# A change to a kernel

A Trainium2 kernel in raw Bass. Each change is traced through the code before it is run; then its result is given, and at the end why.

## The inputs

From the reference program:

~~~python
kernel_name = 'mk_perceiver_d4_seqx_r8_0d1e4b'
~~~

The reference program's inputs, by name, type and shape:

~~~text
x: float32 [16, 64, 256]
ctx_2048: float32 [16, 128, 256]
mask_BxS2_bf1: bool [16, 128]
mask_1xSxS2_ff0: float32 [1, 64, 128]
L0_xattn_Wq: float32 [256, 256]
L0_xattn_bq: float32 [256]
L0_xattn_Wkv: float32 [256, 512]
L0_xattn_bkv: float32 [512]
L0_xattn_Wp: float32 [256, 256]
L0_xattn_bp: float32 [256]
L0_attn_W_Q: float32 [16, 256, 128]
L0_attn_W_K: float32 [16, 256, 128]
L0_attn_W_V: float32 [16, 256, 128]
L0_attn_W_O: float32 [16, 128, 256]
L0_attn_b_Q: float32 [16, 128]
L0_attn_b_K: float32 [16, 128]
L0_attn_b_V: float32 [16, 128]
L0_attn_b_O: float32 [256]
L0_ffn_SU_ug: float32 [256]
L0_ffn_SU_dp: float32 [1024]
L0_ffn_Wscale_ug: float32 [2048]
L0_ffn_Wscale_dp: float32 [256]
L0_ffn_W_up: float32 [1024, 256]
L0_ffn_W_gate: float32 [1024, 256]
L0_ffn_W_down: float32 [256, 1024]
L1_xattn_Wq: float32 [256, 256]
L1_xattn_Wk: float32 [256, 64]
L1_xattn_Wv: float32 [256, 64]
L1_xattn_Wo: float32 [256, 256]
L1_attn_W_in: float32 [256, 1216]
L1_attn_W_out: float32 [512, 256]
L1_attn_dt_bias: float32 [64]
L1_attn_A_log: float32 [64]
L1_attn_D_param: float32 [64]
L1_attn_B_bias: float32 [64, 64]
L1_attn_C_bias: float32 [64, 64]
L1_attn_rope_freqs: float32 [64, 32]
L1_attn_norm_w: float32 [512]
L1_ffn_w_gate: float32 [1024, 256]
L1_ffn_w_up: float32 [1024, 256]
L1_ffn_w_down: float32 [256, 1024]
L2_xattn_Wq: float32 [256, 2048]
L2_xattn_bq: float32 [2048]
L2_xattn_Wk: float32 [256, 512]
L2_xattn_bk: float32 [512]
L2_xattn_Wv: float32 [256, 512]
L2_xattn_bv: float32 [512]
L2_xattn_Wo: float32 [2048, 256]
L2_xattn_qn_w: float32 [128]
L2_xattn_kn_w: float32 [128]
L2_attn_qkv_w: float32 [16, 48]
L2_attn_conv_w0: float32 [8, 1, 3, 3]
L2_attn_conv_b0: float32 [8]
L2_attn_conv_w1: float32 [8, 1, 3, 3]
L2_attn_conv_b1: float32 [8]
L2_attn_proj_w: float32 [16, 16]
L2_attn_proj_b: float32 [16]
L2_attn_ln_w: float32 [16]
L2_attn_ln_b: float32 [16]
L2_ffn_gate_w: float32 [8, 256]
L2_ffn_w1: float32 [8, 352, 256]
L2_ffn_w2: float32 [8, 256, 176]
L3_xattn_ln_w: float32 [256]
L3_xattn_ln_b: float32 [256]
L3_xattn_wq: float32 [2048, 256]
L3_xattn_wq_scale: float32 []
L3_xattn_q_in_scale: float32 [256]
L3_xattn_wqx: float32 [2048, 256]
L3_xattn_wqx_scale: float32 []
L3_xattn_qx_in_scale: float32 [256]
L3_xattn_wk: float32 [1024, 256]
L3_xattn_wk_scale: float32 []
L3_xattn_k_in_scale: float32 [256]
L3_xattn_wv: float32 [1024, 256]
L3_xattn_wv_scale: float32 []
L3_xattn_v_in_scale: float32 [256]
L3_xattn_w_kv_x: float32 [2048, 256]
L3_xattn_qln_w: float32 [128]
L3_xattn_qln_b: float32 [128]
L3_xattn_kln_w: float32 [128]
L3_xattn_kln_b: float32 [128]
L3_xattn_qxln_w: float32 [128]
L3_xattn_qxln_b: float32 [128]
L3_xattn_kxln_w: float32 [128]
L3_xattn_kxln_b: float32 [128]
L3_xattn_wproj: float32 [256, 4096]
L3_xattn_proj_w_scale: float32 []
L3_xattn_proj_in_scale: float32 []
L3_xattn_proj_smooth: float32 [4096]
L3_attn_Wq: float32 [2, 256, 256]
L3_attn_Wk: float32 [2, 256, 256]
L3_attn_Wv: float32 [2, 256, 256]
L3_attn_Wg: float32 [2, 256, 256]
L3_attn_Wo: float32 [2, 256, 256]
L3_attn_gn_gamma: float32 [2, 256]
L3_attn_gn_beta: float32 [2, 256]
L3_attn_W1: float32 [2, 256, 1024]
L3_attn_b1: float32 [2, 1024]
L3_attn_W2: float32 [2, 1024, 256]
L3_attn_b2: float32 [2, 256]
L3_attn_ln_gamma: float32 [256]
L3_attn_ln_beta: float32 [256]
L3_ffn_ln1_w: float32 [256]
L3_ffn_ln2_w: float32 [256]
L3_ffn_kv_d_w: float32 [256, 64]
L3_ffn_q_d_w: float32 [256, 64]
L3_ffn_k_u_w: float32 [64, 128]
L3_ffn_v_u_w: float32 [64, 256]
L3_ffn_q_u_w: float32 [64, 128]
L3_ffn_rope_k_w: float32 [256, 128]
L3_ffn_rope_q_w: float32 [64, 128]
L3_ffn_o_w: float32 [256, 256]
L3_ffn_sh_gate: float32 [256, 128]
L3_ffn_sh_up: float32 [256, 128]
L3_ffn_sh_down: float32 [128, 256]
L3_ffn_r_gate: float32 [7, 256, 128]
L3_ffn_r_up: float32 [7, 256, 128]
L3_ffn_r_down: float32 [7, 128, 256]
L3_ffn_router_w: float32 [256, 7]
L3_ffn_router_b: float32 [7]
~~~

## The kernel

This version passes the check below. Parts that the changes do not touch are left out, as marked.

~~~python
from contextlib import ExitStack
import numpy as np
import concourse.bass as bass
from concourse import mybir
F32 = mybir.dt.float32
BF16 = mybir.dt.bfloat16
ALU = mybir.AluOpType
ACT = mybir.ActivationFunctionType
AX_X = mybir.AxisListType.X
P = 128
B, S, D = 16, 64, 256
SC = 128
TILES = B * S // P
# ... lines 14 to 16 left out
    def __init__(self, sem, n=1, primed=False):
        self.sem, self.n, self.base = sem, n, n if primed else 0
    def value(self, t=0, k=None):
        return t * self.n + (self.base + (self.n if k is None else k))
class Order:
    def __init__(self, eng, sem, t=0):
        self.eng, self.sem, self.own, self.t, self.n, self.seen, self.last = eng, sem, t, t, 0, {}, sem
    def up(self, signal=None):
        if signal is None:
            self.n += 1
            self.last = self.sem
        else:
            self.seen[signal] = self.seen.get(signal, 0) + 1
            self.last = signal.sem
        return self.last
    def at(self, signal=None):
        return self.own * STEPS + self.n if signal is None else signal.value(self.t, self.seen[signal])
# ... lines 34 to 39 left out
    going, done = list(programs), object()
# ... lines 41 to 48 left out
def whole(program):
    for _ in program:
        pass
# ... lines 52 to 59 left out
class Layer:
    def __init__(self, nc, env, name):
        self.nc, self.env, self.name = nc, env, name
# ... lines 63 to 70 left out
        self.order = {e: self.sem(f"{e}_order") for e in ("pe", "dve", "act", "pool")}
# ... lines 72 to 77 left out
    def sb(self, name, shape, dt=F32):
        return self.ctx.enter_context(self.nc.sbuf_tensor(f"{self.name}{self.tag}_{name}", shape, dt))
    def banks(self, n):
        return [self.ctx.enter_context(self.nc.psum_tensor(f"{self.name}{self.tag}_bank{i}", [P, 512], F32)) for i in range(n)]
    def psum(self, name, shape, dt=F32):
        return self.ctx.enter_context(self.nc.psum_tensor(f"{self.name}{self.tag}_{name}", shape, dt))
# ... lines 84 to 88 left out
    def sig(self, name, n=1, primed=False):
        return Signal(self.sem(name), n, primed)
# ... lines 91 to 98 left out
def tile_of(x, t):
    return x[:, bass.ds(t, 1), :].rearrange("p a d -> p (a d)")
def flat(ap):
    return ap.rearrange("p a d -> p (a d)")
class Norm:
    def __init__(self, L, name, eps, centred=True, primed=False):
        self.L, self.eps = L, eps
# ... lines 106 to 112 left out
    def vector(self, o, x):
        v = self.L.nc.vector
        if self.sq is None:
            v.bn_stats(self.stats[:], x).then_inc(o.up(), 1)
            o.eng.wait_ge(o.sem, o.at())
            o.eng.sem_inc(o.up(), 1)
            v.bn_aggr(self.mv[:], self.stats[:]).then_inc(o.up(self.have_var), 1)
            o.eng.wait_ge(self.have_var.sem, o.at(self.have_var))
            yield
            o.eng.wait_ge(self.have_rstd.sem, self.have_rstd.value(o.t))
            v.tensor_scalar(self.y[:], x, self.mv[:, 0:1], self.rstd[:], ALU.subtract, ALU.mult).then_inc(o.up(self.normed), 1)
            o.eng.wait_ge(self.normed.sem, o.at(self.normed))
        else:
            v.tensor_tensor(self.sq[:], x, x, ALU.mult).then_inc(o.up(), 1)
            o.eng.wait_ge(o.sem, o.at())
            v.reduce_sum(self.mv[:, 0:1], self.sq[:], AX_X).then_inc(o.up(), 1)
            o.eng.wait_ge(o.sem, o.at())
            v.tensor_scalar(self.mv[:, 1:2], self.mv[:, 0:1], 1.0 / D, None, ALU.mult).then_inc(o.up(self.have_var), 1)
            o.eng.wait_ge(self.have_var.sem, o.at(self.have_var))
            yield
            o.eng.wait_ge(self.have_rstd.sem, self.have_rstd.value(o.t))
            v.tensor_scalar(self.y[:], x, self.rstd[:], None, ALU.mult).then_inc(o.up(self.normed), 1)
            o.eng.wait_ge(self.normed.sem, o.at(self.normed))
# ... lines 136 to 149 left out
    def scalar(self, o, bank, scale=None, bias=None):
# ... lines 151 to 164 left out
        ins = nc.tensor.matmul(out, wT(c), rhs(c), start=start and n == 0, stop=stop and n == chunks - 1)
# ... lines 166 to 168 left out
        ins = nc.tensor.matmul(out, wT(c), rhs(c), start=start and c == 0, stop=stop and c == chunks - 1)
# ... lines 170 to 186 left out
    def __init__(self, L, name, keys, hd, scale, banks, q, k, v, mask=None, o_bias=None, o_factor=None, meanwhile=None, e=None, pb=None, pt=None, oT=None):
        self.L, self.keys, self.hd, self.scale, self.banks = L, keys, hd, scale, banks
# ... lines 189 to 228 left out
        for half in range(2):
# ... lines 230 to 264 left out
        for half in range(2):
# ... lines 266 to 338 left out
class NormedHeads:
    def __init__(self, L, name, normed, plain, eps, centred, banks, scratch, scales=None):
        self.L, self.normed, self.plain, self.eps, self.centred, self.banks = L, normed, plain, eps, centred, banks
        self.n, self.scales = 4 * len(normed), scales
        sb = lambda x, *shape: L.sb(f"{name}_{x}", [P, self.n, *shape])
# ... lines 344 to 346 left out
        N = len(normed)
# ... lines 348 to 368 left out
        for u, (_, scale, dst) in enumerate(self.plain):
# ... lines 370 to 381 left out
        for u, (_, weight, bias, dst) in enumerate(self.normed):
# ... lines 383 to 398 left out
        first, second = self.stats[:, :, 1:3], self.stats[:, :, 4:6]
# ... lines 400 to 436 left out
    def __init__(self, L, name, experts, inner, xT, w_in, w_out, banks, y_bank, iota, fixed=0, factor=1.0):
        self.L, self.E, self.I, self.xT, self.w_in, self.w_out = L, experts, inner, xT, w_in, w_out
# ... lines 439 to 451 left out
        self.y_ps = L.sig(f"{name}_y_ps")
# ... lines 453 to 508 left out
    def vector(self, o):
        v, I = self.L.nc.vector, self.I
        for e in range(self.E + 2):
            yield
            if e >= self.E:
                continue
            o.eng.wait_ge(self.silu.sem, self.silu.value(o.t, e + 1))
            v.scalar_tensor_tensor(out=self.act[:, e % 2, :], in0=self.hb[e % 2][:, I:2 * I], scalar=self.cw[:, e:e + 1], in1=self.sg[:, e % 2, :],
                                     op0=ALU.mult, op1=ALU.mult).then_inc(o.up(self.act_ready), 1)
class HeadPhase:
    def __init__(self, L, name, banks, fills, rows, dst, weight, bias, eps, centred=True, scale=None):
        self.L, self.banks, self.fills, self.rows, self.dst = L, banks, fills, rows, dst
        self.weight, self.bias, self.eps, self.centred, self.scale = weight, bias, eps, centred, scale
        sb = lambda x, *shape: L.sb(f"{name}_{x}", [P, 8, *shape])
# ... lines 523 to 563 left out
        last = o.up(None if self.centred or self.scale is not None else self.have_rstd)
# ... lines 565 to 586 left out
    def __init__(self, L, name, banks, fills, dst, scale=None, primed=False):
        self.L, self.banks, self.fills, self.dst, self.scale = L, banks, fills, dst, scale
# ... lines 589 to 599 left out
    def __init__(self, L, name, keys, scale, s_bank, t_bank, q, k, v, e, pb, pt, oT, mask=None, o_bias=None, o_factor=None, primed=False):
        self.L, self.keys, self.scale, self.s_bank, self.t_bank = L, keys, scale, s_bank, t_bank
# ... lines 602 to 628 left out
    def mix(self, pe, t, half):
        pe.wait_ge(self.pT_ready.sem, self.pT_ready.value(t, half + 1))
        if half:
            pe.wait_ge(self.out_taken.sem, self.out_taken.value(t, half))
        for h in range(8):
            out = self.s_bank[h // 4][:, (h % 4) * P:(h % 4 + 1) * P]
            if self.keys == S:
                ins = self.L.nc.tensor.matmul(out, self.v(half * 8 + h, 0), self.pt[:, h, :], start=True, stop=True)
            else:
                for b in range(2):
                    ins = self.L.nc.tensor.matmul(out[:, b * S:(b + 1) * S], self.v(half * 8 + h, b), self.pt[:, h, b * S:(b + 1) * S], start=True, stop=True)
        ins.then_inc(self.out_ps.sem, 1)
# ... lines 641 to 643 left out
        self.L.nc.scalar.activation(e, e, ACT.Exp, scale=1.0 if self.mask is not None else self.scale).then_inc(o.up(self.exped), 1)
# ... lines 645 to 662 left out
    def weigh(self, o, g):
        v = self.L.nc.vector
        o.eng.wait_ge(self.exped.sem, self.exped.value(o.t, g + 1))
        e = self.e[:, g, :, :]
        v.reduce_sum(self.sum[:, g, :], e, AX_X).then_inc(o.up(), 1)
        o.eng.wait_ge(o.sem, o.at())
        v.reciprocal(self.inv[:, g, :], self.sum[:, g, :]).then_inc(o.up(), 1)
        o.eng.wait_ge(o.sem, o.at())
        inv = self.inv[:, g, :].unsqueeze(2).broadcast_to([P, self.gh, self.keys])
        if self.keys == S:
            for b in range(2):
                r = slice(b * S, (b + 1) * S)
                v.tensor_tensor(self.pb[r, :, r], e[r], inv[r], ALU.mult).then_inc(o.up(self.probs if b else None), 1)
        else:
            v.tensor_tensor(self.pb[:, g * 8:(g + 1) * 8, :], e, inv, ALU.mult).then_inc(o.up(self.probs), 1)
# ... lines 678 to 685 left out
def l0_xattn(nc, env):
    H, HD, SLOT = 16, 16, 64
    HP = H // 2
# ... lines 689 to 693 left out
    with Layer(nc, env, "l0x") as L:
# ... lines 695 to 717 left out
        norm = Norm(L, "ln", 1e-5)
# ... lines 719 to 732 left out
        out_ps, o_ready, oT_ps, oT_taken, y_ps, tile_done = (L.sig(n) for n in ("out_ps", "o_ready", "oT_ps", "oT_taken", "y_ps", "tile_done"))
# ... lines 734 to 741 left out
        def _(pe):
# ... lines 743 to 747 left out
            mm = nc.tensor.matmul
# ... lines 749 to 806 left out
            def mix(t, h, before):
                if h == 0 and before:
                    pe.wait_ge(o_ready.sem, o_ready.value(t - 1))
                for j in range(KT):
                    if j % (KT // 2) == 0:
                        pe.wait_ge(pT_taken.sem, pT_taken.value(t, 2 * h + 1 + j // (KT // 2)))
                    ins = mm(o_ps[:, h * HD:(h + 1) * HD], pt[:, h % 2, j * P:(j + 1) * P], vv[:, j, h * HD:(h + 1) * HD], start=j == 0, stop=j == KT - 1)
                if h == H - 1:
                    ins.then_inc(out_ps.sem, 1)
# ... lines 816 to 862 left out
            last = TILES - 1
# ... lines 864 to 988 left out
        def _(dve):
# ... lines 990 to 1089 left out
            def tile_steps(o, t, before):
# ... lines 1091 to 1094 left out
                for i in range(H):
# ... lines 1096 to 1108 left out
                    if i == H // 2 - 3:
                        o.t = t + 1
                        normalising = norm.vector(o, tile_of(env.x, t + 1))
# ... lines 1112 to 1136 left out
def l0_attn(nc, env):
    H = 16
    with Layer(nc, env, "l0a") as L:
# ... lines 1140 to 1143 left out
        bank = L.banks(8)
        def one_of_two(n, bank):
# ... lines 1146 to 1156 left out
            y_ps, tile_done = L.sig("y_ps"), L.sig("tile_done")
            def tensor_program(pe, t):
# ... lines 1159 to 1161 left out
                for u in range(12):
                    units.before_fill(pe, t, u)
                    i, kind = u // 3, u % 3
# ... lines 1165 to 1197 left out
            def vector_program(dve, t):
# ... lines 1199 to 1203 left out
                for u in range(12):
                    if kinds[u] == "qk":
                        dve.wait_ge(units.filled.sem, units.filled.value(t, u + 1))
                        dst, bias = (qT, bq) if u % 3 == 0 else (kT, bk)
# ... lines 1208 to 1250 left out
def l0_ffn(nc, env):
# ... lines 1252 to 1254 left out
    with Layer(nc, env, "l0f") as L:
# ... lines 1256 to 1263 left out
        bank = L.banks(8)
        wd_turned, wd_ready = L.sig("wd_turned", 4), L.sig("wd_ready")
        def one_of_two(n, bank):
# ... lines 1267 to 1274 left out
            y_ps, tile_done = L.sig("y_ps"), L.sig("tile_done")
# ... lines 1276 to 1389 left out
def l1_xattn(nc, env):
    H, HD, KV = 16, 16, 4
    NEG = -3.4028234663852886e38
    with Layer(nc, env, "l1x") as L:
# ... lines 1394 to 1398 left out
        bank = L.banks(8)
        def one_of_two(n, bank):
            L.tag = str(n)
            order = L.orders()
            bias = L.sb("bias", [P, H, SC])
# ... lines 1404 to 1413 left out
            y_ps, tile_done = L.sig("y_ps"), L.sig("tile_done")
            def tensor_program(pe, t):
# ... lines 1416 to 1433 left out
                project(nc, bank[2][:, 0:D], lambda c: att.oT[:, c, :], lambda c: wo[:, c, :], DC).then_inc(y_ps.sem, 1)
            def scalar_program(act, t):
# ... lines 1436 to 1439 left out
                nc.scalar.activation(flat(kT[:]), bank[1][:], ACT.Copy).then_inc(o.up(), 1)
                nc.scalar.activation(flat(vv[:]), bank[2][:, 0:P], ACT.Copy).then_inc(o.up(kv_ready), 1)
# ... lines 1442 to 1447 left out
            def gpsimd_program(pool, t):
                o = Order(pool, order["pool"], t)
                yield from norm.pool(o)
                nc.gpsimd.tensor_tensor(bias[:], alibi[:], neg[:, bass.ds(t * 2 + n, 1), :].broadcast_to([P, H, SC]), ALU.add).then_inc(o.up(bias_ready), 1)
# ... lines 1452 to 1454 left out
            def vector_program(dve, t):
                v = nc.vector
                o = Order(dve, order["dve"], t)
                xt = tile_of(env.x, t * 2 + n)
# ... lines 1459 to 1461 left out
                for c in range(DC):
                    v.tensor_tensor(qT[:, 8 * c:8 * c + 8, :], bank[0][:, c * P:(c + 1) * P].unsqueeze(1).broadcast_to([P, 8, P]),
                                      own[:].unsqueeze(2).broadcast_to([P, 8, P]), ALU.mult).then_inc(o.up(q_ready if c else None), 1)
# ... lines 1465 to 1467 left out
                dve.wait_ge(y_ps.sem, y_ps.value(t))
# ... lines 1469 to 1501 left out
        def _(dve):
# ... lines 1503 to 1505 left out
            v.tensor_scalar(flat(neg[:]), flat(key_mask[:]), -1.0, -NEG, ALU.add, ALU.mult).then_inc(s.up(neg_ready), 1)
# ... lines 1507 to 1509 left out
def l1_attn(nc, env):
    H, HP, N = 64, 8, 64
    NG = H // 4
    INNER = H * HP
    TWO_PI = 2.0 * float(np.pi)
    MAGIC = 1.5 * 2.0 ** 23
    with Layer(nc, env, "l1a") as L:
        w_in, w_out = L.sb("w_in", [P, DC, 2 * INNER + 3 * N]), L.sb("w_out", [P, INNER // P, D])
        dt_bias, a_log, d_param = L.sb("dt_bias", [P, H]), L.sb("a_log", [P, H]), L.sb("d_param", [P, H])
        bc_bias = L.sb("bc_bias", [P, 4, NG])
        freqs, norm_w = L.sb("freqs", [H, NG, P]), L.sb("norm_w", [P, INNER // P])
        tri, upto, after = L.sb("tri", [P, P]), L.sb("upto", [P, S]), L.sb("after", [P, P])
        zs, xh, u, dx = (L.sb(n, [P, INNER]) for n in ("silu_z", "xh", "u", "dx"))
        y0, ay, ex, dt, dta = (L.sb(n, [P, H]) for n in ("dt_raw", "dt_abs", "dt_exp", "dt", "dt_a"))
        sq, ss, rs = L.sb("bc_sq", [P, 2, N]), L.sb("bc_ss", [P, 2]), L.sb("bc_rstd", [P, 2])
        bcx = L.sb("bc_spread", [P, 4, 4, 32])
        vt = L.sb("vt", [P, 4, P])
        cum = L.sb("cum", [H, P])
        turn, frac, cs, sn = (L.sb(n, [P, NG * P]) for n in ("turn", "frac", "cos", "sin"))
        v1 = [L.sb(f"v1_{i}", [P, NG, P]) for i in range(2)]
        v2 = [L.sb(f"v2_{i}", [P, NG, P]) for i in range(2)]
        r1 = [L.sb(f"r1_{i}", [P, NG, P]) for i in range(2)]
# ... lines 1532 to 1537 stand in the diff
        sig = L.sig
# ... lines 1539 to 1569 stand in the diff
            for dst, name in ((w_in, "W_in"), (dt_bias, "dt_bias"), (a_log, "A_log"), (d_param, "D_param"), (bc_bias, "bc_bias"), (freqs, "freqs"),
                              (norm_w, "norm_w"), (tri, "tri"), (upto, "upto"), (after, "after"), (w_out, "W_out")):
                sp.dma_start(dst[:], d["L1_attn_" + name]).then_inc(L.dma_in, L.loaded())
        @block.tensor
# ... lines 1574 to 1582 stand in the diff
                pe.wait_ge(norm.ready.sem, norm.ready.value(t))
                for ps, lo, n in ((bank[2], 2 * INNER, 3 * N), (bank[0], 0, INNER), (bank[1], INNER, INNER)):
                    ins = project(nc, ps[:, 0:n], lambda c: norm.yT[:, c, :], lambda c: w_in[:, c, lo:lo + n], DC)
                ins.then_inc(proj_ps.sem, 1)
            def turn_states(t):
                pe.wait_ge(bc_spread.sem, bc_spread.value(t))
                for k in range(4):
                    ins = nc.tensor.transpose(bank[3][:, k * P:(k + 1) * P], bcx[:, k, :, :].rearrange("p r n -> p (r n)"), env.ident[:])
                ins.then_inc(vt_ps.sem, 1)
                pe.wait_ge(dt_ready.sem, dt_ready.value(t))
                mm(bank[2][0:H, 256:384], dt[:], tri[:], start=True, stop=True).then_inc(cum_ps.sem, 1)
            def angles(t):
                pe.wait_ge(cum_ready.sem, cum_ready.value(t))
                pe.wait_ge(vt_ready.sem, vt_ready.value(t))
                for i in range(4):
                    for j in range(4):
                        ins = mm(phi_banks[i][:, j * P:(j + 1) * P], freqs[:, 4 * i + j, :], cum[:], start=True, stop=True)
                    ins.then_inc(phi_ps.sem, 1)
            project_in(0)
            turn_states(0)
            angles(0)
            with pe.Fori(0, TILES) as t:
                pe.wait_ge(frac_ready.sem, frac_ready.value(t))
                for r in range(2):
# ... lines 1607 to 1652 stand in the diff
                ins.then_inc(gT_ps.sem, 1)
                pe.wait_ge(gT_ready.sem, gT_ready.value(t))
                project(nc, bank[7][:, 0:D], lambda c: gT[:, c, :], lambda c: w_out[:, c, :], INNER // P).then_inc(out_ps.sem, 1)
        @block.scalar
        def _(act):
            act.wait_ge(L.dma_in, 16 * L.loads)
            s = nc.scalar
            s.activation(a_neg[:], a_log[:], ACT.Exp).then_inc(a_exp.sem, 1)
            def soft_plus(o):
# ... lines 1662 to 1666 left out
                s.activation(ex[:], ex[:], ACT.Ln, bias=1.0).then_inc(o.up(ln1p_ready), 1)
                o.eng.wait_ge(ln1p_ready.sem, o.at(ln1p_ready))
                s.activation(xh[:], bank[1][:], ACT.Copy).then_inc(o.up(x_taken), 1)
                o.eng.wait_ge(x_taken.sem, o.at(x_taken))
            def states_out(o):
                act.wait_ge(vt_ps.sem, vt_ps.value(o.t))
                s.activation(flat(vt[:]), bank[3][:], ACT.Copy).then_inc(o.up(vt_ready), 1)
                o.eng.wait_ge(vt_ready.sem, o.at(vt_ready))
# ... lines 1675 to 1680 stand in the diff
                o.eng.wait_ge(sin_ready.sem, o.at(sin_ready))
                s.activation(turn[:], frac[:], ACT.Abs).then_inc(o.up(), 1)
                o.eng.wait_ge(o.sem, o.at())
                s.activation(cs[:], turn[:], ACT.Sin, scale=-TWO_PI, bias=env.half_pi[:]).then_inc(o.up(cos_ready), 1)
                o.eng.wait_ge(cos_ready.sem, o.at(cos_ready))
            first = Order(act, L.sem("act_first_order"))
# ... lines 1687 to 1698 stand in the diff
                        h = 16 * r + 8 * j
                        s.activation(flat(decay[:, h:h + 8, :]), bank[4 + j][:], ACT.Exp).then_inc(o.up(exp_ready if j else None), 1)
                o.t = t + 1
# ... lines 1702 to 1712 stand in the diff
        def _(pool):
            pool.wait_ge(L.dma_in, 16 * L.loads)
            g_ = nc.gpsimd
            def norms(o):
                whole(norm.pool(o))
# ... lines 1718 to 1745 stand in the diff
                pool.wait_ge(g_var.sem, g_var.value(t))
                g_.tensor_tensor(grs[:], gss[:], env.neg_half[:], ALU.pow).then_inc(o.up(g_rstd), 1)
# ... lines 1748 to 1751 left out
        def _(dve):
            v = nc.vector
            dve.wait_ge(L.dma_in, 16 * L.loads)
# ... lines 1755 to 1760 stand in the diff
            def time_steps(o):
                dve.wait_ge(proj_ps.sem, proj_ps.value(o.t))
# ... lines 1763 to 1774 left out
                for k in range(2):
                    src = bank[2][:, k * N:(k + 1) * N].rearrange("p (e n) -> p e n", e=2).unsqueeze(2).broadcast_to([P, 2, 4, 32])
                    v.tensor_scalar(bcx[:, 2 * k:2 * k + 2, :, :], src, rs[:, k:k + 1], None, ALU.mult).then_inc(o.up(bc_spread if k else None), 1)
                dve.wait_ge(ln1p_ready.sem, ln1p_ready.value(o.t))
                v.scalar_tensor_tensor(out=dt[:], in0=y0[:], scalar=0.0, in1=ex[:], op0=ALU.max, op1=ALU.add).then_inc(o.up(), 1)
                o.eng.wait_ge(o.sem, o.at())
# ... lines 1781 to 1788 stand in the diff
                    v.tensor_scalar(turn[:, c], phi_banks[i][:], MAGIC, -MAGIC, ALU.add, ALU.add).then_inc(o.up(), 1)
                    o.eng.wait_ge(o.sem, o.at())
                    v.tensor_tensor(frac[:, c], phi_banks[i][:], turn[:, c], ALU.subtract).then_inc(o.up(frac_ready if i == 3 else None), 1)
            first = Order(dve, L.sem("dve_first_order"))
# ... lines 1793 to 1840 stand in the diff
                dve.wait_ge(z_taken.sem, z_taken.value(t))
                v.scalar_tensor_tensor(out=g[:], in0=bank[6][:], scalar=float(N) ** -0.5, in1=dx[:], op0=ALU.mult, op1=ALU.add).then_inc(o.up(), 1)
                dve.wait_ge(o.sem, o.at())
                v.tensor_tensor(g[:], g[:], zs[:], ALU.mult).then_inc(o.up(), 1)
# ... lines 1845 to 1850 left out
                dve.wait_ge(g_var.sem, o.at(g_var))
# ... lines 1852 to 1857 stand in the diff
                dve.wait_ge(o.sem, o.at())
                dve.sem_inc(o.sem, o.rest())
def l1_ffn(nc, env):
# ... lines 1861 to 1863 left out
    with Layer(nc, env, "l1f") as L:
# ... lines 1865 to 1870 left out
        def one_of_two(n):
# ... lines 1872 to 1877 left out
            g_ps, u_ps = L.psum("g_ps", [P, 512]), L.psum("u_ps", [P, 512])
# ... lines 1879 to 1883 left out
            y_ps, tile_done = L.sig("y_ps"), L.sig("tile_done")
            def quantise(o, x, width, scale, inv, q, done):
# ... lines 1886 to 1896 left out
                v.tensor_scalar(q[:], r[:, 0:width], -128.0, None, ALU.max).then_inc(o.up(done), 1)
                o.eng.wait_ge(o.last, o.at(done))
            def tensor_program(pe, t):
# ... lines 1900 to 1906 left out
                for j in range(2):
# ... lines 1908 to 1910 left out
                    for w, ps in (("gate", g_ps), ("up", u_ps)):
# ... lines 1912 to 1920 left out
                project(nc, y_bank[:, 0:D], lambda c: hqT[:, c * P:(c + 1) * P], lambda c: wq["down"][:, c * D:(c + 1) * D], FC).then_inc(y_ps.sem, 1)
            def scalar_program(act, t):
# ... lines 1923 to 1930 left out
                for j in range(2):
                    yield
                    act.wait_ge(hid_ps.sem, hid_ps.value(t, j + 1))
                    s.activation(gate[:, j * 512:(j + 1) * 512], g_ps[:], ACT.Silu, scale=sc_g[:]).then_inc(o.up(gate_ready), 1)
# ... lines 1935 to 1945 left out
            def vector_program(dve, t):
                v = nc.vector
                o = Order(dve, order["dve"], t)
                xt = tile_of(env.x, t * 2 + n)
# ... lines 1950 to 1980 left out
        def _(pe):
            mm = nc.tensor.matmul
            pe.wait_ge(sums.sem, sums.value())
            mm(tiles[0]["bank"][:, 0:4], ones[:], total[:], start=True, stop=True).then_inc(total_ps.sem, 1)
# ... lines 1985 to 2012 left out
            v.tensor_scalar(ws[:], tiles[0]["bank"][:, 0:4], 1.0 / (FF * D), 1e-5, ALU.mult, ALU.add).then_inc(s.up(), 1)
# ... lines 2014 to 2025 left out
def l2_xattn(nc, env):
    H, KV = 16, 4
    with Layer(nc, env, "l2x") as L:
        wq, wk, wv, wo = L.sb("wq", [P, DC, H * P]), L.sb("wk", [P, DC, KV * P]), L.sb("wv", [P, DC, KV * P]), L.sb("wo", [P, H, D])
        bv = L.sb("bv", [P, H])
        NB = H + KV
        bias, bias_rest = L.sb("bias", [3, NB * P]), L.sb("bias_rest", [3, NB * P])
# ... lines 2033 to 2040 left out
        bank = L.banks(8)
        s_bank, t_bank, pair = bank[0:2], bank[2:4], (bank[4:6], bank[6:8])
        y_bank, ln_bank = t_bank[0][:, 0:D], t_bank[1]
        norm = Norm(L, "ln", 1e-5)
# ... lines 2045 to 2068 left out
        y_ps, tile_done = L.sig("y_ps"), L.sig("tile_done", primed=True)
# ... lines 2070 to 2176 left out
        def _(dve):
# ... lines 2178 to 2184 left out
            hi, mid, lo = bias_part
# ... lines 2186 to 2201 left out
            with dve.Fori(0, TILES) as t:
# ... lines 2203 to 2205 left out
                normalising = norm.vector(o, tile_of(env.x, t + 1))
# ... lines 2207 to 2229 left out
def l2_attn(nc, env):
    N8, C, W = 8, 16, 16
    with Layer(nc, env, "l2a") as L:
# ... lines 2233 to 2248 left out
        bank = L.banks(8)
        norm = Norm(L, "ln", 1e-5, primed=True)
        x_stored, xs_loaded, res_stored, back_loaded = (L.sem(n) for n in ("x_stored", "xs_loaded", "res_stored", "back_loaded"))
        qkv_ps, qkv_ready = L.sig("qkv_ps"), L.sig("qkv_ready", primed=True)
        row_ready, attT_ps, attT_ready, proj_ps, pr_ready = (L.sig(n) for n in ("row_ready", "attT_ps", "attT_ready", "proj_ps", "pr_ready"))
# ... lines 2254 to 2285 left out
        def mix(eng, o, branch):
            x, out, p, t = view(qkv, branch, 2 * C), view(att_v, branch, 0), sc[branch], tmp[branch]
            for k in range(8):
                eng.tensor_tensor(t[k % 2][:], p[:, :, :, k].unsqueeze(3).broadcast_to(full), x[:, :, k, :].unsqueeze(2).broadcast_to(full), ALU.mult).then_inc(o.up(), 1)
                o.eng.wait_ge(o.sem, o.at())
                eng.tensor_tensor(out, out, t[k % 2][:], ALU.add).then_inc(o.up(), 1)
            o.eng.wait_ge(o.sem, o.at())
# ... lines 2293 to 2464 left out
        bank = L.banks(8)
# ... lines 2466 to 2551 left out
        self.L = L
# ... lines 2553 to 2555 left out
    def __call__(self, o, dst, src, done=None):
# ... lines 2557 to 2570 left out
def l3_xattn(nc, env):
    H, G = 16, 8
    with Layer(nc, env, "l3x") as L:
# ... lines 2574 to 2592 left out
        bank = L.banks(8)
        s_bank, t_bank, pair = bank[0:2], bank[2:4], (bank[4:6], bank[6:8])
        y_bank, ln_bank = t_bank[0][:, 0:D], t_bank[1]
        norm, ln = Norm(L, "n", 1e-5), Norm(L, "ln", 1e-5)
        ctx_loaded = L.sig("ctx_loaded", 16)
        xq_ready, cat_ready = L.sig("xq_ready"), L.sig("cat_ready", 4)
        own_y_ps, own_y_taken, y_ps, tile_done = L.sig("own_y_ps"), L.sig("own_y_taken"), L.sig("y_ps"), L.sig("tile_done", primed=True)
# ... lines 2600 to 2606 left out
        def heads(name, n, fills, dst, weight, scale=None):
            return HeadPhase(L, name, pair[n], fills, rows_[n], dst, hw(weight + "_w"), hw(weight + "_b"), 1e-5, scale=scale)
# ... lines 2609 to 2870 left out
    LAYERS_, H, HD, FF = 2, 8, 32, 1024
# ... lines 2872 to 2878 left out
        decay, own = L.sb("decay", [P, H, P]), L.sb("own", [P, 4])
        bank = L.banks(8)
# ... lines 2881 to 3079 left out
    H, NE, I = 16, 8, 128
# ... lines 3081 to 3084 left out
        cos, sin = L.sb("cos", [P, DC, P]), L.sb("sin", [P, DC, P])
# ... lines 3086 to 3089 left out
        bank = L.banks(8)
# ... lines 3091 to 3244 left out
        env = Env()
        env.dram = dram
        env.x = ctx.enter_context(nc.sbuf_tensor("x_stream", [P, TILES + 1, D], F32))
        env.ident = ctx.enter_context(nc.sbuf_tensor("ident", [P, P], F32))
        env.neg_half = ctx.enter_context(nc.sbuf_tensor("neg_half", [P, 1], F32))
        env.euler = ctx.enter_context(nc.sbuf_tensor("euler", [P, 1], F32))
        env.eps = {e: ctx.enter_context(nc.sbuf_tensor(f"eps_{n}", [P, 1], F32)) for n, e in enumerate((1e-5, 1e-6))}
        env.half_pi = ctx.enter_context(nc.sbuf_tensor("half_pi", [P, 1], F32))
        env.ones_row = ctx.enter_context(nc.sbuf_tensor("ones_row", [1, 512], F32))
# ... lines 3254 to 3332 left out
    s_ = np.arange(S)
    up = (s_[:, None] <= s_[None, :]).astype(np.float32)
# ... lines 3335 to 3370 left out
    both = lambda fn, a: np.ascontiguousarray(np.stack([fn(a[l]) for l in range(2)], 1))
# ... lines 3372 to 3385 left out
    def place(k_rows, at, w_lat, w_rope, rope_cols=range(8)):
# ... lines 3387 to 3400 left out
    up = np.concatenate([g("sh_up")[None], g("r_up")])
# ... lines 3402 to 3423 left out
~~~

## The check

Each version is built for the chip and then run in the instruction-level simulator with its race detector on. The run must end, and the outputs must be finite and agree with the reference within bounds. A version can fail by a data race, a semaphore race, a deadlock, NaN or inf, wrong values, a read of memory that it has not written, or a refusal by the build. The simulator fills memory that was never written with NaN and refuses most reads of bytes that still belong to an earlier tile.

## Change 1, to the kernel above

~~~diff
--- before.py
+++ after.py
@@ -1532,6 +1532,9 @@
         r2 = [L.sb(f"r2_{i}", [P, NG, P]) for i in range(2)]
         steps_, decay = L.sb("steps", [P, 16, S]), L.sb("decay", [P, H, S])
         gm = L.sb("gm", [P, H, S])
+        BIG = -2.0 ** 15
+        later, same = L.sb("later", [S, 2, S], BF16), L.sb("same", [S, 8, S], BF16)
+        later_f = L.sb("later_f", [S, S])
         g, gsq, gss, grs, gT = L.sb("g", [P, INNER]), L.sb("g_sq", [P, INNER]), L.sb("g_ss", [P, 1]), L.sb("g_rstd", [P, 1]), L.sb("gT", [P, INNER // P, P])
         bank = L.banks(8)
         norm = Norm(L, "ln", 1e-5)
@@ -1539,31 +1542,14 @@
         proj_ps, z_taken, x_taken, raw_ready, ln1p_ready, dt_ready = (sig(n) for n in ("proj_ps", "z_taken", "x_taken", "raw_ready", "ln1p_ready", "dt_ready"))
         bc_var, bc_rstd, bc_spread, vt_ps, vt_ready = (sig(n) for n in ("bc_var", "bc_rstd", "bc_spread_ready", "vt_ps", "vt_ready"))
         cum_ps, cum_ready, phi_ps, frac_ready, sin_ready, cos_ready = sig("cum_ps"), sig("cum_ready"), sig("phi_ps", 4), sig("frac_ready"), sig("sin_ready"), sig("cos_ready")
-        b_ready, c_ready, steps_ready, diff_ps, exp_ready, decay_ready = sig("b_ready"), sig("c_ready"), sig("steps_ready", 2), sig("diff_ps", 4), sig("exp_ready", 4), sig("decay_ready", 4)
-        late_steps_ready, c_started, c_second = sig("late_steps_ready", 2), sig("c_started"), sig("c_second_ready")
+        roped, c_biased, steps_ready, diff_ps, exp_ready = sig("roped", 2), sig("c_biased"), sig("steps_ready", 4), sig("diff_ps", 4), sig("exp_ready", 4)
+        masks_set = sig("masks_set")
         g_ps, gm_ready, y_ps, g_var, g_rstd, g_ready = sig("g_ps", 2), sig("gm_ready", 2), sig("y_ps"), sig("g_var"), sig("g_rstd_ready"), sig("g_ready")
         gT_ps, gT_ready, out_ps, tile_done, u_ready = sig("gT_ps"), sig("gT_ready"), sig("out_ps"), sig("tile_done"), sig("u_ready")
         a_neg, a_exp = L.sb("a_neg", [P, H]), L.sig("a_exp")
         phi_banks = (bank[3], bank[4], bank[5], bank[2])
         f = lambda m: m[:].rearrange("p g t -> p (g t)")
         block = L.block()
-        def rotate(eng, o, kind, done):
-            a, b, x, y = v1[kind], v2[kind], r1[kind], r2[kind]
-            eng.tensor_tensor(f(x), f(a), cs[:], ALU.mult).then_inc(o.up(), 1)
-            eng.tensor_tensor(f(y), f(a), sn[:], ALU.mult).then_inc(o.up(), 1)
-            o.eng.wait_ge(o.sem, o.at())
-            eng.tensor_tensor(f(a), f(b), sn[:], ALU.mult).then_inc(o.up(), 1)
-            eng.tensor_tensor(f(b), f(b), cs[:], ALU.mult).then_inc(o.up(), 1)
-            o.eng.wait_ge(o.sem, o.at())
-            eng.tensor_tensor(f(x), f(x), f(a), ALU.subtract).then_inc(o.up(), 1)
-            eng.tensor_tensor(f(y), f(y), f(b), ALU.add).then_inc(o.up(), 1)
-            o.eng.wait_ge(o.sem, o.at())
-            o.eng.sem_inc(done.sem, 1)
-        def biased(eng, o, kind):
-            for e, dst in enumerate((v1[kind], v2[kind])):
-                eng.tensor_tensor(dst[:], vt[:, 2 * kind + e, :].unsqueeze(1).broadcast_to([P, NG, P]),
-                                    bc_bias[:, 2 * kind + e, :].unsqueeze(2).broadcast_to([P, NG, P]), ALU.add).then_inc(o.up(), 1)
-            o.eng.wait_ge(o.sem, o.at())
         @block.sync
         def _(sp):
             d = env.dram
@@ -1574,9 +1560,27 @@
         def _(pe):
             pe.wait_ge(L.dma_in, 16 * L.loads)
             mm = nc.tensor.matmul
+            pe.wait_ge(masks_set.sem, masks_set.value())
             def differences():
                 for j in range(2):
-                    ins = mm(bank[4 + j][:], after[:], flat(steps_[:, 8 * j:8 * j + 8, :]), start=True, stop=True)
+                    mm(bank[4 + j][:], later[:].rearrange("p b s -> p (b s)"), same[:].rearrange("p h s -> p (h s)"), start=True, stop=False)
+                    ins = mm(bank[4 + j][:], after[:], flat(steps_[:, 8 * j:8 * j + 8, :]), start=False, stop=True)
+                ins.then_inc(diff_ps.sem, 1)
+            def group_scores(half):
+                for j in range(8):
+                    for hh in range(4):
+                        for b in range(2):
+                            out = bank[hh][b * S:(b + 1) * S, j * S:(j + 1) * S]
+                            r = slice(hh * 32, (hh + 1) * 32)
+                            tok = slice(b * S, (b + 1) * S)
+                            mm(out, r1[0][r, 8 * half + j, tok], r1[1][r, 8 * half + j, tok], start=True, stop=False)
+                            ins = mm(out, r2[0][r, 8 * half + j, tok], r2[1][r, 8 * half + j, tok], start=False, stop=True)
+                ins.then_inc(g_ps.sem, 1)
+            def mix(lo, hi):
+                for h in range(lo, hi):
+                    for b in range(2):
+                        r = slice(b * S, (b + 1) * S)
+                        ins = mm(bank[6][r, h * HP:(h + 1) * HP], gm[r, h, :], u[r, h * HP:(h + 1) * HP], start=True, stop=True)
                 return ins
             def project_in(t):
                 whole(norm.tensor(pe, t, bank[7]))
@@ -1607,46 +1611,29 @@
                     pe.wait_ge(steps_ready.sem, steps_ready.value(t, r + 1))
                     if r:
                         pe.wait_ge(exp_ready.sem, exp_ready.value(t, r))
-                    differences().then_inc(diff_ps.sem, 1)
-                pe.wait_ge(b_ready.sem, b_ready.value(t))
-                pe.wait_ge(c_ready.sem, c_ready.value(t))
-                pe.wait_ge(c_second.sem, c_second.value(t))
+                    differences()
                 pe.wait_ge(z_taken.sem, z_taken.value(t))
                 pe.wait_ge(x_taken.sem, x_taken.value(t))
-                for half in range(2):
-                    if half:
-                        pe.wait_ge(late_steps_ready.sem, late_steps_ready.value(t, 2))
-                        pe.wait_ge(exp_ready.sem, exp_ready.value(t, 3))
-                        differences().then_inc(diff_ps.sem, 1)
-                        pe.wait_ge(gm_ready.sem, gm_ready.value(t, 1))
-                    for j in range(8):
-                        if half == 0 and j == 4:
-                            pe.wait_ge(late_steps_ready.sem, late_steps_ready.value(t, 1))
-                            pe.wait_ge(exp_ready.sem, exp_ready.value(t, 2))
-                            differences().then_inc(diff_ps.sem, 1)
-                        for hh in range(4):
-                            for b in range(2):
-                                out = bank[hh][b * S:(b + 1) * S, j * S:(j + 1) * S]
-                                r = slice(hh * 32, (hh + 1) * 32)
-                                tok = slice(b * S, (b + 1) * S)
-                                mm(out, r1[0][r, 8 * half + j, tok], r1[1][r, 8 * half + j, tok], start=True, stop=False)
-                                ins = mm(out, r2[0][r, 8 * half + j, tok], r2[1][r, 8 * half + j, tok], start=False, stop=True)
-                    ins.then_inc(g_ps.sem, 1)
+                pe.wait_ge(roped.sem, roped.value(t, 1))
+                group_scores(0)
+                for r in range(2, 4):
+                    pe.wait_ge(steps_ready.sem, steps_ready.value(t, r + 1))
+                    pe.wait_ge(exp_ready.sem, exp_ready.value(t, r))
+                    differences()
+                pe.wait_ge(gm_ready.sem, gm_ready.value(t, 1))
+                pe.wait_ge(roped.sem, roped.value(t, 2))
+                group_scores(1)
                 pe.wait_ge(u_ready.sem, u_ready.value(t))
+                pe.sem_inc(L.order["pe"], 1)
+                mix(0, H // 2)
                 pe.wait_ge(gm_ready.sem, gm_ready.value(t, 2))
                 project_in(t + 1)
                 pe.sem_inc(L.order["pe"], 1)
-                for h in range(H):
-                    if h == H // 4:
-                        turn_states(t + 1)
-                    if h == H // 2:
-                        angles(t + 1)
-                    if h in (H // 4, H // 2):
-                        pe.sem_inc(L.order["pe"], 1)
-                    for b in range(2):
-                        r = slice(b * S, (b + 1) * S)
-                        ins = mm(bank[6][r, h * HP:(h + 1) * HP], gm[r, h, :], u[r, h * HP:(h + 1) * HP], start=True, stop=True)
-                ins.then_inc(y_ps.sem, 1)
+                mix(H // 2, 3 * H // 4)
+                turn_states(t + 1)
+                pe.sem_inc(L.order["pe"], 1)
+                mix(3 * H // 4, H).then_inc(y_ps.sem, 1)
+                angles(t + 1)
                 pe.wait_ge(g_ready.sem, g_ready.value(t))
                 for c in range(INNER // P):
                     ins = nc.tensor.transpose(bank[7][:, c * P:(c + 1) * P], g[:, c * P:(c + 1) * P], env.ident[:])
@@ -1675,6 +1662,11 @@
                 act.wait_ge(cum_ps.sem, cum_ps.value(o.t))
                 s.activation(cum[:], bank[2][0:H, 256:384], ACT.Copy, scale=1.0 / TWO_PI).then_inc(o.up(cum_ready), 1)
                 o.eng.wait_ge(cum_ready.sem, o.at(cum_ready))
+            def biased_c(o):
+                for e, dst in enumerate((v1[1], v2[1])):
+                    for k in range(NG):
+                        last = e and k == NG - 1
+                        s.activation(dst[:, k, :], vt[:, 2 + e, :], ACT.Identity, bias=bc_bias[:, 2 + e, k:k + 1]).then_inc(o.up(c_biased if last else None), 1)
             def sines(o):
                 act.wait_ge(frac_ready.sem, frac_ready.value(o.t))
                 s.activation(sn[:], frac[:], ACT.Sin, scale=TWO_PI).then_inc(o.up(sin_ready), 1)
@@ -1687,12 +1679,13 @@
             whole(norm.scalar(first, bank[7]))
             soft_plus(first)
             states_out(first)
+            biased_c(first)
             sines(first)
+            act.wait_ge(proj_ps.sem, proj_ps.value(0))
+            s.activation(zs[:], bank[0][:], ACT.Silu).then_inc(first.up(z_taken), 1)
+            act.wait_ge(z_taken.sem, first.at(z_taken))
             with act.Fori(0, TILES) as t:
                 o = Order(act, L.order["act"], t)
-                act.wait_ge(proj_ps.sem, proj_ps.value(t))
-                s.activation(zs[:], bank[0][:], ACT.Silu).then_inc(o.up(z_taken), 1)
-                act.wait_ge(z_taken.sem, o.at(z_taken))
                 for r in range(4):
                     act.wait_ge(diff_ps.sem, diff_ps.value(t, r + 1))
                     for j in range(2):
@@ -1702,11 +1695,17 @@
                 whole(norm.scalar(o, bank[7]))
                 soft_plus(o)
                 states_out(o)
+                act.wait_ge(roped.sem, roped.value(t))
+                biased_c(o)
                 sines(o)
                 o.t = t
                 act.wait_ge(gT_ps.sem, gT_ps.value(t))
                 for c in range(INNER // P):
                     s.activation(gT[:, c, :], bank[7][:, c * P:(c + 1) * P], ACT.Copy, scale=norm_w[:, c:c + 1]).then_inc(o.up(gT_ready if c == 3 else None), 1)
+                o.t = t + 1
+                s.activation(zs[:], bank[0][:], ACT.Silu).then_inc(o.up(z_taken), 1)
+                act.wait_ge(z_taken.sem, o.at(z_taken))
+                o.t = t
                 act.wait_ge(o.sem, o.at())
                 act.sem_inc(o.sem, o.rest())
         @block.gpsimd
@@ -1718,28 +1717,10 @@
                 pool.wait_ge(bc_var.sem, bc_var.value(o.t))
                 g_.tensor_tensor(rs[:], ss[:], env.neg_half[:].broadcast_to([P, 2]), ALU.pow).then_inc(o.up(bc_rstd), 1)
                 o.eng.wait_ge(bc_rstd.sem, o.at(bc_rstd))
-                pool.wait_ge(vt_ready.sem, vt_ready.value(o.t))
-                biased(g_, o, 1)
             first = Order(pool, L.sem("pool_first_order"))
             norms(first)
             with pool.Fori(0, TILES) as t:
                 o = Order(pool, L.order["pool"], t)
-                pool.wait_ge(dt_ready.sem, dt_ready.value(t))
-                for r in range(2):
-                    if r:
-                        pool.wait_ge(diff_ps.sem, diff_ps.value(t, r))
-                    g_.tensor_tensor(steps_[:], dta[:, 16 * r:16 * r + 16].unsqueeze(2).broadcast_to([P, 16, S]), upto[:].unsqueeze(1).broadcast_to([P, 16, S]), ALU.mult).then_inc(o.up(steps_ready), 1)
-                    pool.wait_ge(steps_ready.sem, o.at(steps_ready))
-                pool.wait_ge(cos_ready.sem, cos_ready.value(t))
-                pool.wait_ge(sin_ready.sem, sin_ready.value(t))
-                a, b, x, y = (f(m[1]) for m in (v1, v2, r1, r2))
-                g_.tensor_tensor(x, a, cs[:], ALU.mult).then_inc(o.up(), 1)
-                g_.tensor_tensor(y, a, sn[:], ALU.mult).then_inc(o.up(), 1)
-                pool.wait_ge(o.sem, o.at())
-                g_.tensor_tensor(a, b, sn[:], ALU.mult).then_inc(o.up(c_started), 1)
-                pool.wait_ge(c_started.sem, o.at(c_started))
-                g_.tensor_tensor(x, x, a, ALU.subtract).then_inc(o.up(c_ready), 1)
-                pool.wait_ge(c_ready.sem, o.at(c_ready))
                 o.t = t + 1
                 norms(o)
                 o.t = t
@@ -1755,6 +1736,12 @@
             s_ = Order(dve, L.sem("setup_order"))
             dve.wait_ge(a_exp.sem, a_exp.value())
             v.tensor_scalar(a_neg[:], a_neg[:], -1.0, None, ALU.mult).then_inc(s_.up(), 1)
+            v.tensor_tensor(later_f[:], upto[0:S, :], env.ident[0:S, 0:S], ALU.subtract).then_inc(s_.up(), 1)
+            dve.wait_ge(s_.sem, s_.at())
+            for b in range(2):
+                v.tensor_scalar(later[:, b, :], later_f[:], BIG, None, ALU.mult).then_inc(s_.up(), 1)
+            v.tensor_copy(same[:], env.ident[0:S, 0:S].unsqueeze(1).broadcast_to([S, 8, S])).then_inc(s_.up(masks_set), 1)
+            dve.wait_ge(masks_set.sem, masks_set.value())
             dve.wait_ge(s_.sem, s_.at())
             heads = lambda a: a[:].rearrange("p (h e) -> p h e", e=HP)
             per_head = lambda a: a[:].unsqueeze(2).broadcast_to([P, H, HP])
@@ -1781,8 +1768,6 @@
                 v.tensor_tensor(dta[:], dt[:], a_neg[:], ALU.mult).then_inc(o.up(dt_ready), 1)
                 o.eng.wait_ge(dt_ready.sem, o.at(dt_ready))
             def fractions(o):
-                dve.wait_ge(vt_ready.sem, vt_ready.value(o.t))
-                biased(v, o, 0)
                 for i in range(4):
                     dve.wait_ge(phi_ps.sem, phi_ps.value(o.t, i + 1))
                     c = slice(i * 512, (i + 1) * 512)
@@ -1793,48 +1778,75 @@
             whole(norm.vector(first, tile_of(env.x, 0)))
             time_steps(first)
             fractions(first)
+            def biased_b(o):
+                dve.wait_ge(vt_ready.sem, vt_ready.value(o.t))
+                for e, dst in enumerate((v1[0], v2[0])):
+                    v.tensor_tensor(dst[:], vt[:, e, :].unsqueeze(1).broadcast_to([P, NG, P]),
+                                    bc_bias[:, e, :].unsqueeze(2).broadcast_to([P, NG, P]), ALU.add).then_inc(o.up(), 1)
+                o.eng.wait_ge(o.sem, o.at())
+            def steps_of(o, r):
+                if r:
+                    dve.wait_ge(diff_ps.sem, diff_ps.value(o.t, r))
+                v.tensor_tensor(steps_[:], dta[:, 16 * r:16 * r + 16].unsqueeze(2).broadcast_to([P, 16, S]), upto[:].unsqueeze(1).broadcast_to([P, 16, S]), ALU.mult).then_inc(o.up(steps_ready), 1)
+            def rope(o, half, stage):
+                c = slice(half * NG * P // 2, (half + 1) * NG * P // 2)
+                cos, sin = cs[:, c], sn[:, c]
+                both = [tuple(f(m[kind])[:, c] for m in (v1, v2, r1, r2)) for kind in range(2)]
+                if stage == 0:
+                    for a, b, x, y in both:
+                        v.tensor_tensor(x, a, cos, ALU.mult).then_inc(o.up(), 1)
+                        v.tensor_tensor(y, a, sin, ALU.mult).then_inc(o.up(), 1)
+                    dve.wait_ge(o.sem, o.at())
+                if stage == 1:
+                    for a, b, x, y in both:
+                        v.tensor_tensor(a, b, sin, ALU.mult).then_inc(o.up(), 1)
+                        v.tensor_tensor(b, b, cos, ALU.mult).then_inc(o.up(), 1)
+                    dve.wait_ge(o.sem, o.at())
+                if stage == 2:
+                    for kind, (a, b, x, y) in enumerate(both):
+                        v.tensor_tensor(x, x, a, ALU.subtract).then_inc(o.up(), 1)
+                        v.tensor_tensor(y, y, b, ALU.add).then_inc(o.up(roped if kind else None), 1)
+                    dve.wait_ge(o.sem, o.at())
+            def begin(o):
+                dve.wait_ge(x_taken.sem, x_taken.value(o.t))
+                steps_of(o, 0)
+                v.tensor_tensor(heads(u), heads(xh), per_head(dt), ALU.mult).then_inc(o.up(u_ready), 1)
+                v.tensor_tensor(heads(dx), heads(xh), per_head(d_param), ALU.mult).then_inc(o.up(), 1)
+                dve.wait_ge(c_biased.sem, c_biased.value(o.t))
+                dve.wait_ge(cos_ready.sem, cos_ready.value(o.t))
+                dve.wait_ge(sin_ready.sem, sin_ready.value(o.t))
+                rope(o, 0, 0)
+                steps_of(o, 1)
+                rope(o, 0, 1)
+                rope(o, 0, 2)
+            def weigh(o, half):
+                dve.wait_ge(g_ps.sem, g_ps.value(o.t, half + 1))
+                dve.wait_ge(exp_ready.sem, exp_ready.value(o.t, 2 * half + 2))
+                for hh in range(4):
+                    sel = lambda a: a[:].rearrange("p (k q) t -> p k q t", q=4)[:, 8 * half:8 * half + 8, hh, :]
+                    v.tensor_tensor(sel(gm), bank[hh][:].rearrange("p (k t) -> p k t", t=S), sel(decay), ALU.mult).then_inc(o.up(gm_ready if hh == 3 else None), 1)
+            biased_b(first)
+            begin(first)
             with dve.Fori(0, TILES) as t:
                 o = Order(dve, L.order["dve"], t)
                 xt = tile_of(env.x, t)
-                dve.wait_ge(x_taken.sem, x_taken.value(t))
-                v.tensor_tensor(heads(u), heads(xh), per_head(dt), ALU.mult).then_inc(o.up(u_ready), 1)
-                dve.wait_ge(u_ready.sem, o.at(u_ready))
-                v.tensor_tensor(heads(dx), heads(xh), per_head(d_param), ALU.mult).then_inc(o.up(), 1)
-                dve.wait_ge(cos_ready.sem, cos_ready.value(t))
-                dve.wait_ge(sin_ready.sem, sin_ready.value(t))
-                rotate(v, o, 0, b_ready)
-                dve.wait_ge(c_started.sem, c_started.value(t))
-                b, y = f(v2[1]), f(r2[1])
-                v.tensor_tensor(b, b, cs[:], ALU.mult).then_inc(o.up(), 1)
-                dve.wait_ge(o.sem, o.at())
-                v.tensor_tensor(y, y, b, ALU.add).then_inc(o.up(c_second), 1)
-                dve.wait_ge(c_second.sem, o.at(c_second))
-                def steps_of(r):
-                    dve.wait_ge(diff_ps.sem, diff_ps.value(t, r))
-                    v.tensor_tensor(steps_[:], dta[:, 16 * r:16 * r + 16].unsqueeze(2).broadcast_to([P, 16, S]), upto[:].unsqueeze(1).broadcast_to([P, 16, S]), ALU.mult).then_inc(o.up(late_steps_ready), 1)
-                    dve.wait_ge(late_steps_ready.sem, o.at(late_steps_ready))
-                def causal_decay(r):
-                    dve.wait_ge(exp_ready.sem, exp_ready.value(t, r + 1))
-                    h = decay[:, 16 * r:16 * r + 16, :]
-                    v.tensor_tensor(h, h, upto[:].unsqueeze(1).broadcast_to([P, 16, S]), ALU.mult).then_inc(o.up(decay_ready), 1)
-                    dve.wait_ge(decay_ready.sem, o.at(decay_ready))
-                steps_of(2)
-                causal_decay(0)
-                causal_decay(1)
-                steps_of(3)
-                causal_decay(2)
-                for half in range(2):
-                    if half:
-                        causal_decay(3)
-                        o.t = t + 1
-                        whole(norm.vector(o, tile_of(env.x, t + 1)))
-                        o.t = t
-                    dve.wait_ge(g_ps.sem, g_ps.value(t, half + 1))
-                    for hh in range(4):
-                        sel = lambda a: a[:].rearrange("p (k q) t -> p k q t", q=4)[:, 8 * half:8 * half + 8, hh, :]
-                        v.tensor_tensor(sel(gm), bank[hh][:].rearrange("p (k t) -> p k t", t=S), sel(decay), ALU.mult).then_inc(o.up(gm_ready if hh == 3 else None), 1)
+                steps_of(o, 2)
+                rope(o, 1, 0)
+                weigh(o, 0)
+                rope(o, 1, 1)
+                steps_of(o, 3)
+                rope(o, 1, 2)
+                o.t = t + 1
+                normalising = norm.vector(o, tile_of(env.x, t + 1))
+                next(normalising)
+                o.t = t
+                weigh(o, 1)
+                o.t = t + 1
+                whole(normalising)
+                o.t = t
                 o.t = t + 1
                 time_steps(o)
+                biased_b(o)
                 fractions(o)
                 o.t = t
                 dve.wait_ge(y_ps.sem, y_ps.value(t))
@@ -1852,6 +1864,9 @@
                 dve.wait_ge(g_rstd.sem, g_rstd.value(t))
                 v.tensor_scalar(g[:], g[:], grs[:], None, ALU.mult).then_inc(o.up(g_ready), 1)
                 dve.wait_ge(g_ready.sem, o.at(g_ready))
+                o.t = t + 1
+                begin(o)
+                o.t = t
                 dve.wait_ge(out_ps.sem, out_ps.value(t))
                 v.tensor_tensor(xt, xt, bank[7][:, 0:D], ALU.add).then_inc(o.up(tile_done), 1)
                 dve.wait_ge(tile_done.sem, o.at(tile_done))
~~~

### Trace

1. Hunks in order.
 - H1: adds SBUF `later` [64,2,64] BF16, `same` [64,8,64] BF16, `later_f` [64,64] F32.
 - H2: drops `b_ready`, `c_ready`, `late_steps_ready`, `c_started`, `c_second`, `decay_ready`, `rotate`, `biased`. Adds `roped` (2), `c_biased`, `masks_set`. `steps_ready` goes from 2 to 4.
 - H3: PE gets a mask matmul in `differences` (banks 4, 5), `group_scores` (banks 0-3) and `mix` (bank 6).
 - H4: PE loop reordered, with `angles(t + 1)` after `y_ps`.
 - H5: ACT gets `biased_c` (v1[1], v2[1]) and `zs` one tile ahead.
 - H6: Pool loses the steps and rotation work.
 - H7: DVE mask setup.
 - H8: `fractions` loses its bias part.
 - H9: DVE gets `biased_b`, `steps_of`, `rope`, `begin`, `weigh` and a new loop order.
 - H10: DVE calls `begin(o)` for tile t+1 before waiting on `out_ps`.

2. Space. The additions are 256 + 1024 + 256 = 1536 bytes per partition. The large visible buffers include v1, v2, r1, r2 (65536 together), turn, frac, cs, sn (32768), decay and gm (32768), steps 4096, w_in 9728, freqs 8192 and zs, xh, u, dx (8192). With the rest and the environment the sum is near 196,000 bytes, against about 212,992 usable. That leaves well over 5 KiB, so space closes.

3. Do the mask operands hold the right values, and are they written first? `later_f` is `upto` minus the identity, which is 1 where row k < column m. The matmul gives out[p, s] = BIG where s < p. The old code multiplied by `upto[p, s]`, which is zero at exactly those places. exp of about -32768 is 0, and the kept places get 0 added. The first matmul has `start=True` and the second `start=False` over the same full bank, so the accumulation is sound. PE waits on `masks_set.value()`. Its increment is on the last DVE setup op, and the VectorE queue is strict FIFO, so both `later` slices and `same` are written. `later_f` is followed by `dve.wait_ge(s_.sem, s_.at())` before it is read. This part closes.

4. `roped` counts. `begin(first)` gives 1. Iteration 0 gives 2 through `rope(o, 1, 2)`, then `begin` at t+1 gives 3. PE waits `roped.value(t, 1)` = 2t+1 and `roped.value(t, 2)` = 2t+2. ACT waits 2t+2 before `biased_c` rewrites v1[1] and v2[1], and before `sines` rewrites cs and sn. All rope reads of tile t are finished by then. Consistent.

5. `z_taken` and bank 0. The prologue gives 1; iteration t gives t+2 under `o.t = t + 1`. PE waits t+1 before `group_scores(0)`. The new `zs` write comes after `gT_ps(t)`, which follows PE's wait on `g_ready(t)`, so the DVE read `g * zs` of tile t is past. The same chain puts it after `project_in(t + 1)`, which wrote bank 0. It holds.

6. `mix(0, H // 2)` reads gm heads 0 to 31. Does `weigh(o, 0)` write those? `sel` takes k = 0..7 and q = hh, which is heads 4k+hh = 0..31, and `gm_ready.value(t, 1)` is waited for. Heads 32 to 63 are written by `weigh(o, 1)`, and PE waits for `gm_ready.value(t, 2)` before the rest. Bank 6 was last read before `g_ready(t-1)`, which PE has waited on. No overlap.

7. Banks 2 to 5 under `turn_states(t + 1)` and `angles(t + 1)`. `gm_ready(t, 2)` comes after the DVE reads of banks 0-3, and after `exp_ready(t, 4)`, which ends ACT's reads of banks 4 and 5. The cum matmul into bank 2 waits on `dt_ready(t + 1)`, after DVE has read the B/C columns. PE's order increments are three per tile, as before. These are ordered.

8. `steps_ready` with n = 4. `begin(first)` gives 1 and 2. Iteration 0 gives 3 and 4 from `steps_of(o, 2)` and `steps_of(o, 3)`, then `begin(o)` at tile 1 gives 5 and 6. PE waits 4t+r+1. The counts agree.

9. `steps_of` also contains a wait: `if r: dve.wait_ge(diff_ps.sem, diff_ps.value(o.t, r))`. Can each one be met? `diff_ps` has n = 4, so `value(t, k)` = 4t + k. `differences()` increments once per call and each PE iteration calls it four times: r = 0, 1 and then r = 2, 3.
 - Prologue: `begin(first)` reaches `steps_of(o, 1)` and waits for diff_ps >= 1. PE has done `angles(0)`, enters iteration 0, sees `frac_ready` and `steps_ready` >= 1, and gives 1. Met.
 - Iteration 3: `begin(o)` with o.t = 4 waits for 17. PE's iteration 3 ends at 16. It then issues the `out_ps` project without waiting on `tile_done`, enters iteration 4, sees `steps_ready` >= 17 from `steps_of(o, 0)` and gives 17. Met, although DVE stands in front of its own `out_ps` wait.
 - Last iteration: TILES = 16*64/128 = 8 and t = 7. `begin(o)` has o.t = 8. `steps_of(o, 0)` has no wait. `steps_of(o, 1)` waits for diff_ps >= 8*4 + 1 = 33.

10. Does anything give the thirty-third increment? PE runs `with pe.Fori(0, TILES) as t:` for eight iterations, 32 increments in all. The loop's last statement is the `project(...)` with `.then_inc(out_ps.sem, 1)`, and the next line is `@block.scalar`. There is no PE epilogue, and `differences()` has no other caller. The prologue before the loop calls only `project_in(0)`, `turn_states(0)` and `angles(0)`. The wait at 33 is never met.

11. Do the other one-ahead waits in that last `begin` pass? `x_taken(8)`, `c_biased(8)`, `cos_ready(8)` and `sin_ready(8)` all come from ACT's iteration 7. PE's `project_in(8)`, `turn_states(8)` and `angles(8)` feed them, so they are met. Only the feedback from PE's next iteration is missing. DVE stops there, before its wait on `out_ps(7)` and the residual add for tile 7, so the block never ends.

12. Operand legality: `biased_c` uses `ACT.Identity` with a [P,1] SBUF bias, which ScalarE takes. `rope` works on F32 SBUF. `weigh` has one PSUM input. The bodies of `Order.rest`, `STEPS` and `soft_plus` are not printed and nothing here rests on them.

13. Weighing. The masks, bank reuse, gm halves and semaphore counts close. The fault is that `begin(o)` at t = TILES-1 waits on `diff_ps` for a tile that PE never processes. It occurs on every schedule and no ordering fault was found before it. The forecast is that the run hangs in the last iteration of this layer.

Verdict before the run: it deadlocks (chance of passing: 4 in 100).

### Result

The version deadlocked.

~~~text
DeadlockException: Deadlock detected!
simulate(): machine quiescent with 10 timeline(s) still parked — deadlock:
  The program has branches, so an instruction said to be still to come may never run.
  Core 0: DVE is stuck at I-5942 (TensorTensor, kernel.py:1790): l1a_diff_ps (Sem187) is 32 and must be >= 33. Everything found on this core that adds to it has run; PE I-5144 (Matmult, kernel.py:1567) is the last in program order.
  Core 0: PL is stuck at I-5982 (EventSemaphore, just before kernel.py:57): barrier_Pool_Activation_PE_DVE_SP_gather (Sem96) is 3 and must be >= 4. DVE I-5977 (Drain) would add 1, but comes 18 instructions after I-5942, where DVE is stuck; 64 more instructions would add to it.
  Core 0: SP is stuck at I-5980 (EventSemaphore, just after kernel.py:1558): barrier_Pool_Activation_PE_DVE_SP_release (Sem97) is 0 and must be >= 1. PL I-5983 (EventSemaphore, just before kernel.py:57) would add 4, but comes 1 instruction after I-5982, where PL is stuck; 16 more instructions would add to it.
  Core 0: ACT is stuck at I-5974 (EventSemaphore): 
~~~

## Trying a fix

Steps 9 to 11 of the trace found this fault. The first stuck line is DVE's: `l1a_diff_ps` is 32 and must be >= 33, the value `steps_of(o, 1)` in `begin(o)` needs at `o.t` = 8. The PL and SP barrier lines follow from it; the ACT line is cut.

~~~diff
--- before.py
+++ after.py
@@ -1817,5 +1817,4 @@
                 dve.wait_ge(sin_ready.sem, sin_ready.value(o.t))
                 rope(o, 0, 0)
-                steps_of(o, 1)
                 rope(o, 0, 1)
                 rope(o, 0, 2)
@@ -1831,4 +1830,5 @@
                 o = Order(dve, L.order["dve"], t)
                 xt = tile_of(env.x, t)
+                steps_of(o, 1)
                 steps_of(o, 2)
                 rope(o, 1, 0)
~~~

`steps_of(o, 1)` now runs only for tiles 0 to 7, so its waits end at 29 and those of the other rounds at 31. PE can give each `diff_ps` from `steps_of(o, 0)` alone, and `out_ps` never needs the second round, so no new cycle appears. `steps_ready` keeps its order and ends at 33. No space or order count changes. The risk is a race or wrong value that the hang hid, including in unprinted lines. Chance of passing: 82 in 100.

The patched version passed the check.

The run confirms that the block ends with matching outputs; it was not on a chip. The patch cures the fault: each `diff_ps` wait now has its PE trip. It gives up issuing `steps_of(o, 1)` before the `out_ps` wait; the rest of `begin` stays ahead. The forecast's "PE can give each `diff_ps` from `steps_of(o, 0)` alone" is false: that holds for the first of each trip, and rounds 1 to 3 need their own `steps_ready`. Its "`out_ps` never needs the second round" holds only for the next tile's second round: PE reaches a trip's `out_ps` only after all four rounds of that trip.

## Why change 1 failed

A wait for at least a count can pass only if instructions that do run supply that count. The rule comes from the code's counts. Before the change every wait on `diff_ps` was for the tile of its own trip: Pool computed the first two rounds at the top of its loop, and DVE the late two inside its own, so PE's trip for the same tile always stood behind them. A chip would hang too, by those counts: the Trainium skill's page "Debugging Trainium Hangs" lists unsatisfiable semaphore waits among the usual causes (not run).

The trace in hindsight. Steps 9 and 10 decided it. Step 7 holds: `weigh(o, 1)` waits on `exp_ready.value(o.t, 4)`, and PE's order increments are three per tile as before. The old loop had one after `project_in(t + 1)` and two inside the head loop; the new one has one before `mix(0, H // 2)`, one after `project_in` and one after `turn_states`. Step 2's total rested partly on unprinted small buffers; the build that ran settles that the buffers fit. Step 12 is partly false: the lines of `soft_plus` that give `ln1p_ready` and `x_taken` are printed, and step 11 rests on them for `x_taken(8)`. The message bears out step 11: the other one-ahead waits stand before the stuck one in `begin`, so DVE had passed them. The patched version passed, so no second fault showed behind the hang.

To carry over. When a loop body is changed to start the next tile's work, check on the last trip that each wait on another engine has a producer in a trip which that engine does run or in code outside its loop, counting increments against the value awaited.
